# A change to a kernel

A Trainium2 kernel in raw Bass. Each change is traced through the code before it is run; then its result is given, and at the end why.

## The inputs

From the reference program:

~~~python
kernel_name = 'mk_decoder_postln_d4_seqx_r8_2b7f1e'
~~~

The reference program's inputs, by name, type and shape:

~~~text
x: float32 [8, 56, 256]
ctx_512: float32 [8, 1500, 64]
L0_attn_Wq: float32 [256, 2048]
L0_attn_Wk: float32 [256, 1024]
L0_attn_Wv: float32 [256, 1024]
L0_attn_Wg: float32 [256, 8]
L0_attn_Wc: float32 [2048, 256]
L0_attn_bc: float32 [256]
L0_xattn_Wq: float32 [2048, 256]
L0_xattn_w_kc_q: float32 [16, 128, 192]
L0_xattn_w_kc_kv: float32 [16, 128, 64]
L0_xattn_W_qr: float32 [16, 192, 64]
L0_xattn_W_kr: float32 [16, 64, 64]
L0_xattn_Wo: float32 [256, 2048]
L0_ffn_w_router: float32 [256, 128]
L0_ffn_w_gate: float32 [256, 1024]
L0_ffn_w_up: float32 [256, 1024]
L0_ffn_w_down: float32 [128, 256]
L0_ffn_amplitudes: float32 [128, 8, 2]
L0_ffn_expert_scale: float32 [128]
L0_ffn_shared_w_gate: float32 [256, 256]
L0_ffn_shared_w_up: float32 [256, 256]
L0_ffn_shared_w_down: float32 [256, 256]
L1_attn_q_weight: float32 [256, 256]
L1_attn_k_weight: float32 [256, 256]
L1_attn_v_weight: float32 [256, 256]
L1_attn_o_weight: float32 [256, 256]
L1_attn_q_bias: float32 [256]
L1_attn_k_bias: float32 [256]
L1_attn_v_bias: float32 [256]
L1_attn_o_bias: float32 [256]
L1_xattn_Wq: float32 [256, 256]
L1_xattn_Wkv_expand: float32 [512, 64]
L1_xattn_Wout: float32 [256, 256]
L1_ffn_router_w: float32 [16, 256]
L1_ffn_router_bias: float32 [16]
L1_ffn_Wu: float32 [16, 256, 128]
L1_ffn_Wg: float32 [16, 256, 128]
L1_ffn_Wd: float32 [16, 128, 256]
L1_ffn_Su: float32 [1, 256, 256]
L1_ffn_Sg: float32 [1, 256, 256]
L1_ffn_Sd: float32 [1, 256, 256]
L2_attn_q_w: float32 [256, 256]
L2_attn_kv_w: float32 [128, 256]
L2_attn_c_w: float32 [256, 256]
L2_xattn_Wq: float32 [2048, 256]
L2_xattn_w_kc_q: float32 [16, 128, 192]
L2_xattn_w_kc_kv: float32 [16, 128, 64]
L2_xattn_W_qr: float32 [16, 192, 64]
L2_xattn_W_kr: float32 [16, 64, 64]
L2_xattn_Wo: float32 [256, 2048]
L2_ffn_gate_w: float32 [8, 256]
L2_ffn_w_gate: float32 [8, 128, 256]
L2_ffn_w_up: float32 [8, 128, 256]
L2_ffn_w_down: float32 [8, 256, 128]
L2_ffn_sh_gate: float32 [256, 256]
L2_ffn_sh_up: float32 [256, 256]
L2_ffn_sh_down: float32 [256, 256]
L2_ffn_se_gate_w: float32 [1, 256]
L3_attn_norm_w: float32 [256]
L3_attn_wq: float32 [2048, 256]
L3_attn_wk: float32 [2048, 256]
L3_attn_wv: float32 [2048, 256]
L3_attn_wo: float32 [256, 2048]
L3_attn_qA: float32 [16, 256]
L3_attn_qB: float32 [2048, 16]
L3_attn_kA: float32 [16, 256]
L3_attn_kB: float32 [2048, 16]
L3_attn_vA: float32 [16, 256]
L3_attn_vB: float32 [2048, 16]
L3_attn_oA: float32 [16, 2048]
L3_attn_oB: float32 [256, 16]
L3_xattn_Wq: float32 [2048, 256]
L3_xattn_w_kc_q: float32 [16, 128, 192]
L3_xattn_w_kc_kv: float32 [16, 128, 64]
L3_xattn_W_qr: float32 [16, 192, 64]
L3_xattn_W_kr: float32 [16, 64, 64]
L3_xattn_Wo: float32 [256, 2048]
L3_ffn_router_w: float32 [8, 256]
L3_ffn_wg: float32 [8, 256, 176]
L3_ffn_wu: float32 [8, 256, 176]
L3_ffn_wd: float32 [8, 176, 256]
L3_ffn_sg: float32 [256, 352]
L3_ffn_su: float32 [256, 352]
L3_ffn_sd: float32 [352, 256]
~~~

## The kernel

This version passes the check below. Parts that the changes do not touch are left out, as marked.

~~~python
import concourse.bass as bass
from concourse import mybir
from contextlib import ExitStack
F32 = mybir.dt.float32
ALU = mybir.AluOpType
ACT = mybir.ActivationFunctionType
AX = mybir.AxisListType
B, T, D = 8, 56, 256
TP = 64
NT = B * T
J = B // 2
KT = D // 128
# ... lines 13 to 17 left out
        self.handle = handle
        self.base = 0
        self.n = 0
    def next(self):
        self.n += 1
        return self.handle, 1
    def at(self, k):
        return self.base + k
    def last(self):
        return self.base + self.n
class Core:
    def __init__(self, nc, ctx, dram):
        self.nc, self.ctx, self.dram = nc, ctx, dram
        sb = lambda name, shape: ctx.enter_context(nc.sbuf_tensor(name, shape, F32))
        self.arena = sb("arena", [128, ARENA])
        self.x_tok = sb("x_tok", [128, J, D])
        self.x_feat = sb("x_feat", [128, KT, B, TP])
# ... lines 35 to 55 left out
    def sem(self, name):
        return Sem(self.ctx.enter_context(self.nc.semaphore(name)))
    def stage_sem(self):
        if self.taken == len(self.shared):
            self.shared.append(self.sem("stage_%d" % self.taken))
        self.taken += 1
        sem = self.shared[self.taken - 1]
        sem.base, sem.n = sem.base + sem.n, 0
        return sem
    def load(self, eng, group, items):
        if group not in self.loaded:
            self.loaded[group] = self.sem("load_" + group)
        for name, dst in items:
# ... lines 69 to 72 left out
            for to, src in halves:
                eng.dma_start(to, src).then_inc(self.loaded[group].handle, 16)
                self.loaded[group].n += 16
class Stage:
# ... lines 77 to 82 stand in the diff
        self.var_ready = c.stage_sem()
        self.std_ready = c.stage_sem()
        self.factored = c.stage_sem()
        self.normed_dve = c.stage_sem()
        self.normed_act = c.stage_sem()
        self.x_turned = c.stage_sem()
        self.summed, self.groups, self.by_act = True, [range(J)], [0, 1]
        self.order = (0, 2, 1, 3)
        self.rms, self.rms_ready, self.dest = None, None, c.x_tok
# ... lines 92 to 97 stand in the diff
        c.nc.tensor.matmul(c.ps[:, bank, 0:cols], c.ident[:], rhs[:, 0:cols], start=True, stop=True, skip_group_check=True)
# ... lines 99 to 117 left out
def norm_factors(c, s, dve, js):
# ... lines 119 to 123 left out
    if any(j in s.by_act for j in js):
        c.nc.vector.scalar_tensor_tensor(out=c.shift[:, a:b], in0=c.mv[:, a:b, 0], scalar=-1.0, in1=c.rstd[:, a:b],
                                         op0=ALU.mult, op1=ALU.mult).then_inc(*s.factored.next())
def norm_apply(c, s, j):
    c.nc.vector.tensor_scalar(s.dest[:, j, :], y_of(c, s, j) if s.summed else c.x_tok[:, j, :], c.mv[:, j, 0:1],
                              c.rstd[:, j:j + 1], ALU.subtract, ALU.mult).then_inc(*s.normed_dve.next())
def turned(c, s, j):
    return c.ps[:, s.turn_at[j], 0:D].rearrange("p (k b t) -> p k b t", k=KT, b=2)
def norm_vector(c, s, dve, last, groups=None):
# ... lines 133 to 140 left out
def norm_out(c, s, dve):
    for j in range(J):
        if j not in s.by_act:
            dve.wait_ge(s.x_turned.handle, s.x_turned.at(s.order.index(j) + 1))
            if s.rms is not None:
# ... lines 146 to 155 stand in the diff
        a, b = js[0], js[-1] + 1
        act.wait_ge(s.var_ready.handle, s.var_ready.at(b))
        if s.rms is None:
            c.nc.scalar.activation(c.std[:, a:b], c.mv[:, a:b, 1], ACT.Sqrt, bias=c.eps[:]).then_inc(*s.std_ready.next())
        else:
            c.nc.scalar.activation(c.std[:, a:b], c.mv[:, a:b, 1], ACT.Sqrt, bias=c.eps2[:, 0:1], scale=1.0 + 1e-6).then_inc(*s.std_ready.next())
            c.nc.scalar.activation(c.std2[:, a:b], c.mv[:, a:b, 1], ACT.Sqrt, bias=c.eps2[:, 1:2], scale=0.25).then_inc(*s.act_chain.next())
# ... lines 163 to 165 left out
        for j in mine:
            c.nc.scalar.activation(s.dest[:, j, :], y_of(c, s, j) if s.summed else c.x_tok[:, j, :], ACT.Identity,
                                   bias=c.shift[:, j:j + 1], scale=c.rstd[:, j:j + 1]).then_inc(*s.normed_act.next())
# ... lines 169 to 184 stand in the diff
    for k in range(KT):
# ... lines 186 to 223 left out
def l0_attention(c, prefetch):
# ... lines 225 to 254 left out
    out_act = s.sem("copied_act")
    out_dve = s.sem("copied_dve")
# ... lines 257 to 267 left out
    def copied(eng, n):
        if n >= 0:
            done = out_act if n % 2 else out_dve
            eng.wait_ge(done.handle, done.at(n // 2 + 1))
    def copy_out(n):
# ... lines 273 to 278 left out
        if kind == "context":
# ... lines 280 to 294 stand in the diff
                nc.gpsimd.memset(yT[i][:, :, :, T:TP], 0.0).then_inc(*padded.next())
# ... lines 296 to 299 left out
            for g in range(GH):
# ... lines 301 to 303 left out
                for h in range(2):
                    nc.gpsimd.tensor_tensor(diag[g % 2][:, h], c.ident[0:2 * T, 0:2 * T].unsqueeze(1).broadcast_to([2 * T, J, 2 * T]),
# ... lines 306 to 311 stand in the diff
                    m = nc.tensor.matmul(c.ps[:, 0, j * GH:(j + 1) * GH], c.x_feat[:, k, 2 * j:2 * j + 2, :],
                                         wg[:, k, :], start=(k == 0), stop=(k == KT - 1))
            m.then_inc(*gates_in.next())
            for n, (kind, i) in enumerate(banks):
# ... lines 316 to 328 left out
                for k in range(KT):
                    if kind == "v":
                        m = nc.tensor.matmul(c.ps[:, 2 + n % 6, :], c.x_feat[:, k, i // 2 * 2:i // 2 * 2 + 2, :],
                                             wv[:, k, (i % 2) * 512:(i % 2 + 1) * 512],
                                             start=(k == 0), stop=(k == KT - 1))
                    else:
                        w = wk if kind == "k" else wq
                        m = nc.tensor.matmul(c.ps[:, 2 + n % 6, 0:NT], w[:, k, i * HD:(i + 1) * HD],
                                             c.x_feat[:, k, :, 0:T], start=(k == 0), stop=(k == KT - 1))
# ... lines 338 to 404 left out
# ... lines 405 to 410 stand in the diff
# ... lines 411 to 413 left out
            for n in range(1, NB, 2):
                act.wait_ge(projected.handle, projected.at(n + 1))
                nc.scalar.copy(*copy_out(n)).then_inc(*out_act.next())
# ... lines 417 to 422 left out
            def squares(g):
# ... lines 424 to 426 left out
                nc.scalar.activation(square[g % 2], c.ps[:, 6 + g % 2, 0:NT], ACT.Square, scale=HD ** -0.5).then_inc(*squared.next())
            squares(0)
            for g in range(GH):
# ... lines 430 to 432 left out
                for h in range(2):
                    if g > 0:
                        act.wait_ge(y_in.handle, y_in.at(2 * g - 1 + h))
                    nc.scalar.copy(rnorm[:, h], c.ps[:, 4 + h, 0:NT]).then_inc(*rn_in.next())
# ... lines 437 to 442 stand in the diff
# ... lines 443 to 448 left out
            nc.vector.scalar_tensor_tensor(out=lg2, in0=lg3, scalar=-2.0, in1=lg, op0=ALU.mult, op1=ALU.add).then_inc(*lg_in.next())
# ... lines 450 to 456 left out
            nc.vector.tensor_tensor(masked, lg.rearrange("p j g -> p g j").unsqueeze(3).broadcast_to([128, GH, J, T]),
                                         tri.rearrange("p (a b t) -> p a b t", a=1, b=1).broadcast_to([128, GH, J, T]),
                                         ALU.mult).then_inc(*masked_in.next())
            dve.wait_ge(masked_in.handle, masked_in.last())
            for n in range(0, NB, 2):
                dve.wait_ge(projected.handle, projected.at(n + 1))
                nc.vector.tensor_copy(*copy_out(n)).then_inc(*out_dve.next())
                if n in ROTATE_AT:
# ... lines 465 to 471 left out
                    for lo, hi in ((0, LC // 2), (LC // 2, 0)):
                        nc.vector.tensor_tensor(flipped[:, :, :, lo:lo + LC // 2], x[:, :, :, hi:hi + LC // 2],
                                                sn[:, :, :, lo:lo + LC // 2], ALU.mult).then_inc(*s.dve_chain.next())
                    dve.wait_ge(s.dve_chain.handle, s.dve_chain.last())
                    nc.vector.tensor_tensor(x, x, co, ALU.mult).then_inc(*s.dve_chain.next())
# ... lines 477 to 482 left out
            nc.vector.tensor_tensor(g3, g3, causal.unsqueeze(1).broadcast_to([128, GH * J, T]), ALU.mult).then_inc(*s.dve_chain.next())
            dve.wait_ge(s.dve_chain.handle, s.dve_chain.last())
            g4 = gate.rearrange("p (g j o t) -> p g j o t", g=GH, j=J, o=1)
            def weights(g):
# ... lines 487 to 489 left out
                nc.vector.tensor_tensor(a[g % 2].rearrange("p (j r t) -> p j r t", j=J, r=2),
                                             square[g % 2].rearrange("p (j r t) -> p j r t", j=J, r=2),
                                             g4[:, g].broadcast_to([128, J, 2, T]), ALU.mult).then_inc(*a_in.next())
# ... lines 493 to 536 left out
def cross_attention(c, name, o, rope, now, prefetch):
# ... lines 538 to 584 left out
    def parts(u):
        if u == SPLIT:
            return [(0, 0, 0, 64), (1, 1, 0, 64), (0, 1, 64, 128), (1, 0, 64, 128)]
# ... lines 588 to 596 stand in the diff
            sp.wait_ge(lat_in.handle, lat_in.at(4 * NH // 2))
# ... lines 598 to 603 stand in the diff
# ... lines 604 to 615 left out
                    nc.gpsimd.tensor_copy(ctxT[rows, 2 * j + e, at + lo:at + hi], held[i % 2][rows, lo:hi]).then_inc(*ct_in.next())
# ... lines 617 to 622 stand in the diff
            def wide(g):
# ... lines 624 to 641 left out
            def first(h):
                if h >= 2:
                    pe.wait_ge(hk_in.handle, hk_in.at(h - 1))
                for k in range(KT):
                    m = nc.tensor.matmul(c.ps[:, 2 + h % 2, 0:NT], wq[:, k, h, :], c.x_feat[:, k, :, 0:T],
# ... lines 647 to 828 left out
            norm_turn(c, s, pe, 3)
# ... lines 830 to 835 stand in the diff
                for r in range(2):
                    for e in range(2):
                        nc.scalar.copy(q2[e * 64:(e + 1) * 64, :, (2 * p + r + 8 * e) % NH, :],
                                       valid(c.ps[r * 64:(r + 1) * 64, 6 + p % 2, 0:NT])[:, e::2, :]).then_inc(*lat_in.next())
            if rope:
                for h in range(NH + 2):
                    if h < NH:
# ... lines 843 to 845 left out
                        nc.scalar.copy(qhk[h % 2], c.ps[:, 2 + h % 2, 0:NT]).then_inc(*hk_in.next())
                    if h % 2 == 1 and h >= 3:
                        place(h // 2 - 1)
            else:
                for t in range(6):
                    if t < 4:
# ... lines 852 to 854 left out
                        nc.scalar.copy(kz[t % 2].rearrange("p h d -> p (h d)"), c.ps[:, 2 + t % 2, 0:256]).then_inc(*kz_in.next())
# ... lines 856 to 865 left out
            def copy_turned(i, k, r):
                done = turned_hi if r else turned_lo
                act.wait_ge(done.handle, done.at(3 * i + k + 1))
                nc.scalar.copy(pT[i % 2][:, r, 8 * k:8 * k + 8, :],
# ... lines 870 to 879 left out
# ... lines 880 to 885 stand in the diff
# ... lines 886 to 890 left out
            if rope:
                wide_out(0)
                for h in range(NH):
# ... lines 894 to 897 left out
                    for e, f in ((0, 0), (1, 1), (0, 1), (1, 0)):
                        src = e if f == 0 else 1 - e
                        dve.wait_ge(big_mm.handle, big_mm.at(2 * h + 1 + src))
                        nc.vector.tensor_tensor(valid(prod[h % 2][2 * e + f]), valid(c.ps[0:DH, 4 + src, 0:NT]),
                                                tab[:, 2 * e + f, :].unsqueeze(1).broadcast_to([DH, B, T]),
                                                ALU.mult).then_inc(*prod_in.next())
# ... lines 904 to 925 left out
            def divide(i, e):
                dve.wait_ge(recip[e].handle, recip[e].at(i + 1))
                nc.vector.tensor_scalar(probs[i % 2][e], probs[i % 2][e], inv[:, i % 4, e:e + 1], None,
                                        ALU.mult).then_inc(*normed[e].next())
# ... lines 930 to 973 left out
def feed_forward(c, name, f, now, prefetch, store=None, meanwhile=None):
    nc, s = c.nc, Stage(c, name)
    kind, E, last = name[:2], f.experts, store is not None
# ... lines 977 to 983 left out
        s.rms, s.dest = c.at(23900, 2), c.at(W, 1024).rearrange("p (j n) -> p j n", j=J)
# ... lines 985 to 1010 left out
    def of_chunk(n):
        k = f.chunks[n][2]
        a, b = (min((128 * k + p) // f.width, experts - 1) for p in (0, 127))
# ... lines 1014 to 1022 stand in the diff
            if last:
# ... lines 1024 to 1029 stand in the diff
            nc.gpsimd.memset(cand[:, :, E:E + 8], -3.0e38).then_inc(*padded.next())
            nc.gpsimd.memset(top8, -3.0e38).then_inc(*padded.next())
            pool.wait_ge(padded.handle, padded.at(5))
            for i, n in enumerate(weighted):
# ... lines 1034 to 1036 left out
                for step, (e, rows) in enumerate(of_chunk(n)):
# ... lines 1038 to 1041 left out
                    nc.gpsimd.partition_broadcast(tile[0:rows], wideT[e // 4][row:row + 1], channels=rows).then_inc(
# ... lines 1043 to 1048 stand in the diff
                    m = nc.tensor.matmul(c.ps[:, 7, j * f.cols:(j + 1) * f.cols], c.x_feat[:, k, 2 * j:2 * j + 2, :],
# ... lines 1050 to 1054 left out
            def gate_up(n):
# ... lines 1056 to 1058 left out
                for i, w in enumerate((wg, wu)):
                    for k in range(KT):
                        m = nc.tensor.matmul(c.ps[0:m_, bank(n) + i, 0:NT], w[:, k, n * 128:n * 128 + m_],
                                             c.x_feat[:, k, :, 0:T], start=(k == 0), stop=(k == KT - 1))
# ... lines 1063 to 1102 left out
# ... lines 1103 to 1108 stand in the diff
            if f.cols > E:
                act.wait_ge(expin.handle, expin.at(2))
                nc.scalar.activation(small[:, 24:28].rearrange("p (j o) -> p j o", j=J),
                                          c.ps[:, 7, 0:J * f.cols].rearrange("p (j e) -> p j e", j=J)[:, :, E:E + 1],
                                          ACT.Exp, scale=-1.0).then_inc(*exped.next())
# ... lines 1114 to 1120 left out
                act.wait_ge(silu_in.handle, silu_in.last())
# ... lines 1122 to 1127 stand in the diff
            spr = lambda ap: ap.unsqueeze(2).broadcast_to([128, J, E])
            if mixing:
                amp = c.at(f.extra, 16)
                scale = c.at(f.extra + 16, 1)
                V.tensor_tensor(amp, amp, amp, ALU.mult).then_inc(*s.dve_chain.next())
# ... lines 1133 to 1141 left out
                V.tensor_scalar(mix[:, 0:8], mix[:, 0:8], mix[:, 8:9], scale, ALU.mult, ALU.mult).then_inc(*s.dve_chain.next())
# ... lines 1143 to 1146 left out
            def gated(n):
# ... lines 1148 to 1154 left out
                if n in weighted:
                    V.tensor_tensor(sl, up, sl, ALU.mult).then_inc(*s.dve_chain.next())
# ... lines 1157 to 1159 left out
                    V.tensor_tensor(h, valid(tiles[i % len(tiles)][0:m_]), valid(sl), ALU.mult).then_inc(*hid_in.next())
                else:
                    V.tensor_tensor(h, valid(up), valid(sl), ALU.mult).then_inc(*hid_in.next())
# ... lines 1163 to 1178 left out
            if mixing:
# ... lines 1180 to 1183 left out
                V.tensor_tensor(ex, ex, spr(small[:, 4:8]), ALU.mult).then_inc(*s.dve_chain.next())
# ... lines 1185 to 1240 left out
    def __init__(self, c, s, base, hd, scale, mask, v_at=None, residual_in=None, part_at=None):
        self.residual_in = residual_in
        s.y, s.turn_at, s.idle_bank = [(2, 0), (2, 1), (3, 0), (3, 1)], (0, 1, 4, 5), 6
        self.c, self.s, self.hd, self.nm, self.scale, self.mask = c, s, hd, 32 // hd, scale, mask
# ... lines 1245 to 1256 left out
        self.ctx = c.at(o + 6144, 1024).rearrange("p (j n) -> p j n", j=J)
# ... lines 1258 to 1436 left out
def quantise(c, s, dve, tm_in, tmax_in, src, res, cb, small, cb_in, done):
# ... lines 1438 to 1470 left out
    for m in range(7):
        V.scalar_tensor_tensor(out=thr, in0=t1, scalar=2.0 ** (m - 7), in1=cmax, op0=ALU.mult, op1=ALU.is_lt).then_inc(*s.dve_chain.next())
        dve.wait_ge(s.dve_chain.handle, s.dve_chain.last())
        V.scalar_tensor_tensor(out=fac, in0=thr, scalar=1.0, in1=fac, op0=ALU.add, op1=ALU.mult).then_inc(*s.dve_chain.next())
        dve.wait_ge(s.dve_chain.handle, s.dve_chain.last())
    V.tensor_tensor(sc, t1, fac, ALU.mult).then_inc(*s.dve_chain.next())
    dve.wait_ge(s.dve_chain.handle, s.dve_chain.last())
    V.tensor_scalar(sc, sc, 1.0 / 7.0, 1e-9, ALU.mult, ALU.max).then_inc(*s.dve_chain.next())
# ... lines 1479 to 1481 left out
    V.tensor_tensor(r3, r3, spread(inv), ALU.mult).then_inc(*s.dve_chain.next())
# ... lines 1483 to 1487 left out
    V.tensor_tensor(r3, r3, spread(sc), ALU.mult).then_inc(*done.next())
    dve.wait_ge(done.handle, done.last())
WQ4_AT = 24908
def quantise_weights(c, s, dve, step):
# ... lines 1492 to 1498 left out
    elif step == 1:
        V.tensor_scalar(wsc[:, 0:8], wsc[:, 0:8], 1.0 / 7.0, 1e-9, ALU.mult, ALU.max).then_inc(*s.dve_chain.next())
        dve.wait_ge(s.dve_chain.handle, s.dve_chain.last())
        V.reciprocal(wsc[:, 8:16], wsc[:, 0:8]).then_inc(*s.dve_chain.next())
    elif step == 2:
        V.tensor_tensor(wq4, w, wsc[:, 8:16].unsqueeze(2).broadcast_to([128, 8, D]), ALU.mult).then_inc(*s.dve_chain.next())
# ... lines 1505 to 1508 left out
    elif step == 5:
        V.tensor_tensor(wq4, wq4, wsc[:, 0:8].unsqueeze(2).broadcast_to([128, 8, D]), ALU.mult).then_inc(*s.dve_chain.next())
    dve.wait_ge(s.dve_chain.handle, s.dve_chain.last())
def l1_attention(c, now, prefetch):
# ... lines 1513 to 1536 left out
    tm, tmax = small[:, small_at:small_at + CH], small[:, small_at + CH:small_at + 2 * CH]
# ... lines 1538 to 1550 stand in the diff
            for n in range(2):
# ... lines 1552 to 1554 left out
                if n == 0:
                    at.sums(pool)
                    pool.wait_ge(at.eighths.handle, at.eighths.last())
                    pool.wait_ge(at.turned.handle, at.turned.at(4 * at.nm))
                    nc.gpsimd.memset(resP[:, :, :, T:TP], 0.0).then_inc(*at.padded.next())
# ... lines 1560 to 1565 stand in the diff
                    for o in range(2):
# ... lines 1567 to 1603 left out
                    project_out(c, s, j, resP[:, k, 2 * j:2 * j + 2, :], wqT[:, 3, k, :], k == KT - 1)
# ... lines 1605 to 1610 stand in the diff
            act.wait_ge(cb_in.handle, cb_in.at(1))
# ... lines 1612 to 1625 left out
            for i in range(2):
                for r in range(2):
                    nc.scalar.copy(at.v[r * TP:(r + 1) * TP, 2 * i:2 * i + 2, r, :],
# ... lines 1629 to 1633 left out
            act.wait_ge(at.turned.handle, at.turned.at(4 * at.nm))
            nc.scalar.copy(cbP[:, :, :, 0:T].rearrange("p k b t -> p (k b) t"),
                           cbx.rearrange("p (a t) -> p a t", t=T)).then_inc(*cbp_in.next())
# ... lines 1637 to 1642 stand in the diff
                V.tensor_copy(valid(src[:, k * NT:(k + 1) * NT]), c.x_feat[:, k, :, 0:T]).then_inc(*s.dve_chain.next())
# ... lines 1644 to 1647 left out
            for k in range(KT):
                dve.wait_ge(proj.handle, proj.at(k + 1))
                for m in range(at.nm):
                    V.tensor_scalar(at.k[:, m, k, :, 0:T], valid(c.ps[:, 2 + k, 0:NT]), bias[:, 2 + k:3 + k],
                                         c.heads8[:, m:m + 1], ALU.add, ALU.mult).then_inc(*at.k_in.next())
# ... lines 1653 to 1669 left out
def l1_cross(c, now, prefetch):
# ... lines 1671 to 1674 left out
    lat = c.at(5632, 512, 64).rearrange("p (b t) -> p b t", b=B)
# ... lines 1676 to 1692 stand in the diff
                    m = nc.tensor.matmul(c.ps[:, 2 + m_, 0:NT], wq[:, k, m_ * 128:(m_ + 1) * 128],
                                         c.x_feat[:, k, :, 0:T], start=(k == 0), stop=(k == KT - 1))
# ... lines 1695 to 1704 left out
# ... lines 1705 to 1710 stand in the diff
                nc.scalar.copy(at.q[:, k, :, 0:T], valid(c.ps[:, 2 + k, 0:NT])).then_inc(*at.q_in.next())
            for k in range(KT):
                act.wait_ge(proj.handle, proj.at(2 + k + 1))
                for m in range(at.nm):
                    nc.scalar.activation(at.k[:, m, k, :, 0:T], valid(c.ps[:, 4 + k, 0:NT]), ACT.Copy,
                                              scale=c.heads16[:, m:m + 1]).then_inc(*at.k_in.next())
            act.wait_ge(proj.handle, proj.at(5))
            for i in range(2):
                for r in range(2):
                    nc.scalar.copy(at.v[r * TP:(r + 1) * TP, 2 * i:2 * i + 2, r, :],
                       c.ps[r * TP:(r + 1) * TP, 6 + i, :].rearrange("p (g n) -> p g n", g=2)).then_inc(*at.v_in.next())
            at.scalar(act)
# ... lines 1723 to 1728 stand in the diff
def L2_ATTN_LOADS(c):
    return [("L2a_W", c.at(32500, 5 * 512)), ("L2a_Wo", c.at(35060, 512)), ("L2a_rope", c.at(35572, 2 * T)),
            ("causal_add2", c.at(35684, T))]
def l2_attention(c, now, prefetch):
# ... lines 1733 to 1737 left out
    at = SmallHeads(c, s, 16384, 16, 0.25, mask)
# ... lines 1739 to 1755 stand in the diff
                for k in range(KT):
                    m = nc.tensor.matmul(c.ps[:, n, 0:NT], w[:, w_, k, m_ * 128:(m_ + 1) * 128],
                                         c.x_feat[:, k, :, 0:T], start=(k == 0), stop=(k == KT - 1))
                m.then_inc(*proj.next())
            pe.wait_ge(rotated.handle, rotated.at(2))
            for g in range(4):
                m = value_tile(c, c.ps[:, g // 2, (g % 2) * D:(g % 2 + 1) * D], [c.x_feat[:, k] for k in range(KT)],
# ... lines 1763 to 1765 left out
            output_of(c, s, at, pe, wo)
# ... lines 1767 to 1772 stand in the diff
                for m in range(at.nm):
                    nc.scalar.activation(at.k[:, m, k, :, 0:T], valid(turned_k[k]), ACT.Copy,
                                              scale=c.heads16[:, m:m + 1]).then_inc(*at.k_in.next())
            act.wait_ge(proj.handle, proj.at(9))
            for i in range(2):
                for r in range(2):
                    nc.scalar.copy(at.v[r * TP:(r + 1) * TP, 2 * i:2 * i + 2, r, :],
                       c.ps[r * TP:(r + 1) * TP, i, :].rearrange("p (g n) -> p g n", g=2)).then_inc(*at.v_in.next())
            at.scalar(act)
# ... lines 1782 to 1787 stand in the diff
                dve.wait_ge(proj.handle, proj.at(2 * n + 2))
                for i in range(2):
                    V.tensor_tensor(valid(prod[i]), valid(c.ps[:, 2 * n + i, 0:NT]),
                                         tab[:, i, :].unsqueeze(1).broadcast_to([128, B, T]), ALU.mult).then_inc(*s.dve_chain.next())
# ... lines 1792 to 1806 left out
def l3_attention(c, now, prefetch):
# ... lines 1808 to 1829 left out
    q_mm, k_mm, prod_in, qk_in, scored, shifted, exped, p_in, turned, pt_in, y_mm, y_in, out_mm = (
        s.sem(x) for x in ("q_mm", "k_mm", "prod_in", "qk_in", "scored", "shifted", "exped", "p_in", "turned",
# ... lines 1832 to 1840 left out
    def lora_target(i, r):
        if i < 3:
            r = (r % 2) * 4 + r // 2 if i == 2 else r
            return w[i].rearrange("p (k n) -> p k n", k=KT)[:, r // 4, (r % 4) * 512:(r % 4 + 1) * 512]
# ... lines 1845 to 1859 stand in the diff
                nc.gpsimd.memset(p[i][:, :, T:TP], 0.0).then_inc(*padded.next())
            pool.wait_ge(padded.handle, padded.at(6))
            for n in range(2 * NH):
# ... lines 1863 to 1865 left out
                nc.gpsimd.tensor_tensor(valid(b), valid(b), tab[:, 1, :].unsqueeze(1).broadcast_to([128, B, T]),
                                        ALU.mult).then_inc(*turned_in.next())
# ... lines 1868 to 1871 left out
                dst = q[h % 2][:, :, 0:T] if n % 2 == 0 else kk[h % 2]
# ... lines 1873 to 1878 stand in the diff
# ... lines 1879 to 1934 left out
            def turn(h):
# ... lines 1936 to 1940 left out
                t.then_inc(*turned.next())
# ... lines 1942 to 1972 left out
# ... lines 1973 to 1978 stand in the diff
                nc.scalar.copy(v[:, g, r * 512:(r + 1) * 512], c.ps[:, v_bank(n), :]).then_inc(*v_act.next())
            def swap(h, i):
# ... lines 1981 to 1984 left out
                for e in range(2):
                    lo, hi = e * 64, (1 - e) * 64
                    nc.scalar.copy(prod[2 * i + 1][lo:lo + 64], c.ps[hi:hi + 64, 2 + i, 0:NT]).then_inc(*swapped.next())
            for h in range(NH + 2):
# ... lines 1989 to 1991 left out
                if h >= 2:
                    g = h - 2
                    act.wait_ge(turned.handle, turned.at(g + 1))
                    if g >= 2:
                        act.wait_ge(y_mm.handle, y_mm.at(g - 1))
                    nc.scalar.copy(pT[g % 2].rearrange("p g q -> p (g q)"), c.ps[:, 5, 0:256]).then_inc(*pt_in.next())
                if 1 <= h <= NH:
                    g = h - 1
                    act.wait_ge(shifted.handle, shifted.at(g + 1))
                    nc.scalar.activation(p[g % 2][:, :, 0:T], p[g % 2][:, :, 0:T], ACT.Exp, scale=HD ** -0.5).then_inc(*exped.next())
                if h >= 2:
# ... lines 2003 to 2006 left out
                    for r in range(2):
                        nc.scalar.copy(yT[g % 2].rearrange("p (a r e) t -> p r a e t", r=2, e=2)[:, r, :, :, 0:T],
                                            c.ps[:, 6 + r, 0:4 * T].rearrange("p (a e t) -> p a e t", a=2, e=2)).then_inc(*y_in.next())
# ... lines 2010 to 2015 stand in the diff
            for j in range(J):
                V.tensor_scalar(c.x_tok[:, j, :], y_of(c, s, j), c.mv[:, j, 0:1], c.rstd2[:, j:j + 1], ALU.subtract,
                                ALU.mult).then_inc(*doubled.next())
            dve.wait_ge(c.loaded["L3_attn"].handle, 16 * c.expect["L3_attn"])
            done = [0] * 4
            for i, r in folds:
# ... lines 2022 to 2024 left out
                V.scalar_tensor_tensor(out=t, in0=c.ps[:, lora_bank(i, r), :], scalar=1.0 / 16, in1=t,
                                       op0=ALU.mult, op1=ALU.add).then_inc(*lora_in.next())
            dve.wait_ge(c.loaded["L3_small"].handle, 16 * 3)
            dve.wait_ge(padded.handle, padded.at(6))
            def rotate(n):
# ... lines 2030 to 2033 left out
                V.tensor_tensor(valid(prod[2 * i]), valid(c.ps[:, 2 + i, 0:NT]),
                                tab[:, 0, :].unsqueeze(1).broadcast_to([128, B, T]), ALU.mult).then_inc(*prod_in.next())
            def shift(h):
                dve.wait_ge(scored.handle, scored.at(h + 1))
                if h - 1 > 0:
                    dve.wait_ge(turned.handle, turned.at(h - 1))
# ... lines 2040 to 2046 left out
            def divide(h):
# ... lines 2048 to 2053 left out
                V.tensor_tensor(r, r, small[:, 24:28].unsqueeze(2).broadcast_to([128, J, T]), ALU.mult).then_inc(*p_in.next())
# ... lines 2055 to 2083 left out
def decoder_program(nc, dram, out):
    with ExitStack() as ctx:
# ... lines 2086 to 2095 left out
        def stage_l0_attn():
            l0_attention(c, lambda sp: c.load(sp, "L0_xattn_first", pick(x0, "Wqr", "Wkr", "Wq")))
        def stage_l0_x():
# ... lines 2099 to 2101 left out
        def stage_l0_ffn():
# ... lines 2103 to 2107 left out
        def stage_l1_attn():
            l1_attention(c, [], nothing)
        def stage_l1_x():
            l1_cross(c, [], lambda sp: c.load(sp, "L1_ffn", pick(
                fl["L1_ffn"], "down", "router", "extra")))
        def stage_l1_ffn():
# ... lines 2114 to 2128 left out
        def stage_l3_x():
            cross_attention(c, "L3_xattn", X3_AT, False, [("L3_xattn_next", pick(x3, "Wq")), ("L3_xattn_last", pick(x3, "kckv", "Wo"))],
# ... lines 2131 to 2136 stand in the diff
def lay_out(i, np):
    f = lambda n: np.asarray(i[n])
# ... lines 2139 to 2150 left out
    out["x_feat"] = xf.reshape(128, -1)
    ctx = f("ctx_512")
    out["ctx"] = np.ascontiguousarray(ctx.reshape(J, 2, LP, LT, LC).transpose(2, 0, 3, 1, 4).reshape(LP, -1))
# ... lines 2154 to 2269 left out
~~~

## The check

Each version is built for the chip and then run in the instruction-level simulator with its race detector on. The run must end, and the outputs must be finite and agree with the reference within bounds. A version can fail by a data race, a semaphore race, a deadlock, NaN or inf, wrong values, a read of memory that it has not written, or a refusal by the build. The simulator fills memory that was never written with NaN and refuses most reads of bytes that still belong to an earlier tile. The race detector takes semaphore waits and drains, with what follows from them, as order. Queue order serves between TensorE's matmuls and transposes, except in the row-tile case below; on another engine it does not order a compute instruction's write after an earlier compute instruction's read, whatever the distance. It also counts as data races, when nothing orders them, two engines on one PSUM bank and 32-partition quadrant, reads included; two matmuls from different row tiles of one tiling mode into one bank and quadrant; and two Pool instructions in which different Q7 cores both read or both write the same 16 partitions, the cores being counted from each operand's start partition. A wait on an engine's compute instruction covers its earlier compute instructions. Most reads of SBUF or PSUM bytes last written under another tensor's name are refused, padding included.

## Change 1, to the kernel above

~~~diff
--- before.py
+++ after.py
@@ -77,6 +77,7 @@
     def __init__(self, c, name):
         self.c, self.name = c, name
         c.taken = 0
+        self.copied_dve, self.copied_act = c.stage_sem(), c.stage_sem()
         self.dve_chain = c.stage_sem()
         self.act_chain = c.stage_sem()
         self.y_done = c.stage_sem()
@@ -92,6 +93,10 @@
         self.y, self.turn_at, self.idle_bank = [(0, 0), (0, 1), (1, 0), (1, 1)], (2, 3, 5, 6), 7
     def sem(self, what):
         return self.c.stage_sem()
+    def begin(self, eng):
+        if self.copied_dve.base:
+            eng.wait_ge(self.copied_dve.handle, self.copied_dve.base)
+            eng.wait_ge(self.copied_act.handle, self.copied_act.base)
 def keep_busy(c, bank, n, rhs=None, cols=512):
     rhs = c.ctx_feat[:, 0, :] if rhs is None else rhs
     for _ in range(n):
@@ -146,10 +151,9 @@
                 dve.wait_ge(c.loaded["L3_small"].handle, 16 * 3)
                 for k in range(KT):
                     c.nc.vector.tensor_scalar(c.x_feat[:, k, 2 * j:2 * j + 2, :], turned(c, s, j)[:, k], s.rms[:, k:k + 1], None,
-                                              ALU.mult).then_inc(*s.dve_chain.next())
+                                              ALU.mult).then_inc(*s.copied_dve.next())
                 continue
-            c.nc.vector.tensor_copy(c.x_feat[:, :, 2 * j:2 * j + 2, :], turned(c, s, j)).then_inc(*s.dve_chain.next())
-    dve.wait_ge(s.dve_chain.handle, s.dve_chain.last())
+            c.nc.vector.tensor_copy(c.x_feat[:, :, 2 * j:2 * j + 2, :], turned(c, s, j)).then_inc(*s.copied_dve.next())
 def norm_scalar(c, s, act, last):
     c.nc.scalar.activation(c.warm[:], c.eps[:], ACT.Sqrt).then_inc(*s.act_chain.next())
     for n, js in enumerate(s.groups):
@@ -169,16 +173,16 @@
     act.wait_ge(s.std_ready.handle, s.std_ready.last())
     if last:
         return
+    act.wait_ge(s.act_chain.handle, s.act_chain.last())
     for j in s.by_act:
         act.wait_ge(s.x_turned.handle, s.x_turned.at(s.order.index(j) + 1))
         if s.rms is not None:
             act.wait_ge(c.loaded["L3_small"].handle, 16 * 3)
             for k in range(KT):
                 c.nc.scalar.activation(c.x_feat[:, k, 2 * j:2 * j + 2, :], turned(c, s, j)[:, k], ACT.Copy,
-                                       scale=s.rms[:, k:k + 1]).then_inc(*s.act_chain.next())
+                                       scale=s.rms[:, k:k + 1]).then_inc(*s.copied_act.next())
             continue
-        c.nc.scalar.copy(c.x_feat[:, :, 2 * j:2 * j + 2, :], turned(c, s, j)).then_inc(*s.act_chain.next())
-    act.wait_ge(s.act_chain.handle, s.act_chain.last())
+        c.nc.scalar.copy(c.x_feat[:, :, 2 * j:2 * j + 2, :], turned(c, s, j)).then_inc(*s.copied_act.next())
 def norm_turn(c, s, pe, j):
     done, mates = (s.normed_act, s.by_act) if j in s.by_act else (s.normed_dve, [i for i in range(J) if i not in s.by_act])
     pe.wait_ge(done.handle, done.at(mates.index(j) + 1))
@@ -280,15 +284,18 @@
             j, g = i // (LT // 4), i % (LT // 4)
             return c.ctx_feat[:, j, g * 4 * LP:(g + 1) * 4 * LP], bank[:, 0:4 * LP]
         return v[:, i // 2, (i % 2) * 512:(i % 2 + 1) * 512], bank
-    with nc.Block(no_gpsimd_drain=True) as block:
+    block = c.block
+    if True:
         @block.sync
         def _(sp):
+            s.begin(sp)
             for group, items in L0_LOADS(c):
                 c.load(sp, group, items)
             sp.wait_ge(projected.handle, projected.at(NB))
             prefetch(sp)
         @block.gpsimd
         def _(pool):
+            s.begin(pool)
             nc.gpsimd.memset(kT[:, :, :, T:TP], 0.0).then_inc(*padded.next())
             pool.wait_ge(rotated.handle, rotated.at(J))
             for i in range(2):
@@ -306,6 +313,7 @@
                                             rsum[:, :, h].unsqueeze(2).broadcast_to([2 * T, J, 2 * T]), ALU.mult).then_inc(*diag_in.next())
         @block.tensor
         def _(pe):
+            s.begin(pe)
             pe.wait_ge(c.loaded["L0_start"].handle, c.loaded["L0_start"].n)
             for j in range(J):
                 for k in range(KT):
@@ -405,6 +413,7 @@
             norm_tensor(c, s, pe, False)
         @block.scalar
         def _(act):
+            s.begin(act)
             act.wait_ge(lg_in.handle, lg_in.at(1))
             nc.scalar.activation(lg2, lg2, ACT.Exp, scale=-1.0).then_inc(*lg_exp.next())
             act.wait_ge(lg_exp.handle, lg_exp.last())
@@ -437,6 +446,7 @@
             norm_scalar(c, s, act, False)
         @block.vector
         def _(dve):
+            s.begin(dve)
             nc.vector.memset(c.eps[:], 1e-5).then_inc(*s.dve_chain.next())
             nc.vector.memset(c.eps2[:, 0:1], 1e-11).then_inc(*s.dve_chain.next())
             nc.vector.memset(c.eps2[:, 1:2], 0.25e-5).then_inc(*s.dve_chain.next())
@@ -588,9 +598,11 @@
         return [(0, 0, 0, 128), (1, 1, 0, 128)] if u < SPLIT else [(1, 0, 0, 128), (0, 1, 0, 128)]
     def placed(i):
         return 2 * (i + 1) + 2 * ((i + UNITS - SPLIT) // UNITS)
-    with nc.Block(no_gpsimd_drain=True) as block:
+    block = c.block
+    if True:
         @block.sync
         def _(sp):
+            s.begin(sp)
             for group, items in now:
                 c.load(sp, group, items)
             sp.wait_ge(wide_in.handle, wide_in.at(4))
@@ -598,6 +610,7 @@
             prefetch(sp)
         @block.gpsimd
         def _(pool):
+            s.begin(pool)
             nc.gpsimd.memset(ctxT[:, :, HALF:HALF + TP - T], 0.0).then_inc(*padded.next())
             if rope:
                 for h in range(NH):
@@ -617,6 +630,7 @@
             pool.wait_ge(ct_in.handle, ct_in.last())
         @block.tensor
         def _(pe):
+            s.begin(pe)
             def arrived(group):
                 pe.wait_ge(c.loaded[name + group].handle, 16 * c.expect[name + group])
             arrived("_first")
@@ -830,6 +844,7 @@
             keep_busy(c, s.idle_bank, 1, None, 256)
         @block.scalar
         def _(act):
+            s.begin(act)
             nc.scalar.activation(c.warm[:], c.eps[:], ACT.Exp).then_inc(*s.act_chain.next())
             def place(p):
                 act.wait_ge(lat_mm.handle, lat_mm.at(p + 1))
@@ -880,6 +895,7 @@
             norm_scalar(c, s, act, False)
         @block.vector
         def _(dve):
+            s.begin(dve)
             def wide_out(g):
                 for r in range(2):
                     dve.wait_ge(wide_mm[r].handle, wide_mm[r].at(g + 1))
@@ -1014,9 +1030,11 @@
         return [(b, 128)] + ([(a, f.width * (a + 1) - 128 * k)] if a != b else [])
     def bank(n):
         return 2 + 3 * (n % 2)
-    with nc.Block(no_gpsimd_drain=True) as block:
+    block = c.block
+    if True:
         @block.sync
         def _(sp):
+            s.begin(sp)
             if now:
                 c.load(sp, name + "_late", now)
             prefetch(sp)
@@ -1024,6 +1042,7 @@
                 norm_store(c, s, sp, store)
         @block.gpsimd
         def _(pool):
+            s.begin(pool)
             for i in range(2):
                 nc.gpsimd.memset(hid[i][:, :, T:TP], 0.0).then_inc(*padded.next())
             nc.gpsimd.memset(mixed if mixing else comb, 0.0).then_inc(*padded.next())
@@ -1043,6 +1062,7 @@
                         *(bc_in if step + 1 == len(of_chunk(n)) else bc_half).next())
         @block.tensor
         def _(pe):
+            s.begin(pe)
             pe.wait_ge(c.loaded[name].handle, 16 * c.expect[name])
             for j in range(J):
                 for k in range(KT):
@@ -1103,6 +1123,7 @@
             norm_tensor(c, s, pe, last)
         @block.scalar
         def _(act):
+            s.begin(act)
             act.wait_ge(expin.handle, expin.at(1))
             nc.scalar.activation(ex, ex, ACT.Exp).then_inc(*exped.next())
             act.wait_ge(exped.handle, exped.last())
@@ -1122,6 +1143,7 @@
             norm_scalar(c, s, act, last)
         @block.vector
         def _(dve):
+            s.begin(dve)
             V = nc.vector
             dve.wait_ge(c.loaded[name].handle, 16 * c.expect[name])
             dve.wait_ge(padded.handle, padded.at(5))
@@ -1538,13 +1560,16 @@
     def spread_bias(act):
         nc.scalar.copy(cbx.rearrange("p (n l) -> p n l", l=CL),
                        cb.unsqueeze(2).broadcast_to([128, KT * CH, CL])).then_inc(*cbx_in.next())
-    with nc.Block(no_gpsimd_drain=True) as block:
+    block = c.block
+    if True:
         @block.sync
         def _(sp):
+            s.begin(sp)
             c.load(sp, "L1_attn", now)
             prefetch(sp)
         @block.gpsimd
         def _(pool):
+            s.begin(pool)
             at.pool(pool)
             nc.gpsimd.memset(vT[:, :, :, T:TP], 0.0).then_inc(*at.padded.next())
             pool.wait_ge(at.padded.handle, at.padded.at(at.padded.n))
@@ -1560,6 +1585,7 @@
                     nc.gpsimd.memset(cbP[:, :, :, T:TP], 0.0).then_inc(*at.padded.next())
         @block.tensor
         def _(pe):
+            s.begin(pe)
             pe.wait_ge(c.loaded["L1_attn"].handle, 16 * c.expect["L1_attn"])
             for w_ in range(4):
                 for k in range(KT):
@@ -1605,6 +1631,7 @@
             norm_tensor(c, s, pe, False)
         @block.scalar
         def _(act):
+            s.begin(act)
             for w_ in range(4):
                 act.wait_ge(wt_mm.handle, wt_mm.at(w_ + 1))
                 nc.scalar.copy(wqT[:, w_].rearrange("p k n -> p (k n)"), c.ps[:, 2 + w_, :]).then_inc(*wt_in.next())
@@ -1637,6 +1664,7 @@
             norm_scalar(c, s, act, False)
         @block.vector
         def _(dve):
+            s.begin(dve)
             V = nc.vector
             dve.wait_ge(c.loaded["L1_attn"].handle, 16 * c.expect["L1_attn"])
             for k in range(KT):
@@ -1676,17 +1704,21 @@
     mask = c.at(37700, T)
     at = SmallHeads(c, s, 15360, 16, 0.25, mask, 0)
     proj = s.sem("proj")
-    with nc.Block(no_gpsimd_drain=True) as block:
+    block = c.block
+    if True:
         @block.sync
         def _(sp):
+            s.begin(sp)
             c.load(sp, "L1_xattn", now)
             prefetch(sp)
         @block.gpsimd
         def _(pool):
+            s.begin(pool)
             at.pool(pool)
             at.sums(pool)
         @block.tensor
         def _(pe):
+            s.begin(pe)
             pe.wait_ge(c.loaded["L1_xattn"].handle, 16 * c.expect["L1_xattn"])
             for m_ in range(2):
                 for k in range(KT):
@@ -1705,6 +1737,7 @@
             norm_tensor(c, s, pe, False)
         @block.scalar
         def _(act):
+            s.begin(act)
             act.wait_ge(at.padded.handle, at.padded.at(at.pads))
             for k in range(KT):
                 act.wait_ge(proj.handle, proj.at(k + 1))
@@ -1723,6 +1756,7 @@
             norm_scalar(c, s, act, False)
         @block.vector
         def _(dve):
+            s.begin(dve)
             dve.wait_ge(c.loaded["L1_xattn"].handle, 16 * c.expect["L1_xattn"])
             at.vector(dve)
             norm_vector(c, s, dve, False)
@@ -1739,17 +1773,21 @@
     prod = [c.at(at.end + i * NT, NT) for i in range(2)]
     turned_k = [c.at(at.end + (2 + i) * NT, NT) for i in range(2)]
     proj, rotated = s.sem("proj"), s.sem("rotated")
-    with nc.Block(no_gpsimd_drain=True) as block:
+    block = c.block
+    if True:
         @block.sync
         def _(sp):
+            s.begin(sp)
             c.load(sp, "L2_attn", now)
             prefetch(sp)
         @block.gpsimd
         def _(pool):
+            s.begin(pool)
             at.pool(pool)
             at.sums(pool)
         @block.tensor
         def _(pe):
+            s.begin(pe)
             pe.wait_ge(c.loaded["L2_attn"].handle, 16 * c.expect["L2_attn"])
             for n in range(8):
                 w_, m_ = (1 - n // 4) * 2 + n % 2, n // 2 % 2
@@ -1767,6 +1805,7 @@
             norm_tensor(c, s, pe, False)
         @block.scalar
         def _(act):
+            s.begin(act)
             act.wait_ge(at.padded.handle, at.padded.at(at.pads))
             for k in range(KT):
                 act.wait_ge(rotated.handle, rotated.at(k + 1))
@@ -1782,6 +1821,7 @@
             norm_scalar(c, s, act, False)
         @block.vector
         def _(dve):
+            s.begin(dve)
             V = nc.vector
             dve.wait_ge(c.loaded["L2_attn"].handle, 16 * c.expect["L2_attn"])
             for n in range(4):
@@ -1845,15 +1885,18 @@
         return w[3][:, r * 512:(r + 1) * 512]
     def v_bank(n):
         return (6, 7, 4, 5)[n % 4]
-    with nc.Block(no_gpsimd_drain=True) as block:
+    block = c.block
+    if True:
         @block.sync
         def _(sp):
+            s.begin(sp)
             c.load(sp, "L3_attn", now)
             sp.wait_ge(v_mm.handle, v_mm.at(16))
             sp.wait_ge(lora_in.handle, lora_in.at(len(folds)))
             prefetch(sp)
         @block.gpsimd
         def _(pool):
+            s.begin(pool)
             for i in range(2):
                 nc.gpsimd.memset(q[i][:, :, T:TP], 0.0).then_inc(*padded.next())
                 nc.gpsimd.memset(yT[i][:, :, T:TP], 0.0).then_inc(*padded.next())
@@ -1873,6 +1916,7 @@
                 nc.gpsimd.tensor_tensor(dst, valid(a), valid(b), ALU.subtract).then_inc(*qk_in.next())
         @block.tensor
         def _(pe):
+            s.begin(pe)
             pe.wait_ge(c.loaded["L3_attn"].handle, 16 * c.expect["L3_attn"])
             def lora(i, r):
                 rows = slice(32 * i, 32 * i + 32)
@@ -1973,6 +2017,7 @@
             norm_tensor(c, s, pe, False)
         @block.scalar
         def _(act):
+            s.begin(act)
             for n in range(16):
                 r, g = n // 4, n % 4
                 act.wait_ge(v_mm.handle, v_mm.at(n + 1))
@@ -2010,6 +2055,7 @@
             norm_scalar(c, s, act, False)
         @block.vector
         def _(dve):
+            s.begin(dve)
             V = nc.vector
             V.reciprocal(c.rstd2[:], c.std2[:]).then_inc(*s.dve_chain.next())
             dve.wait_ge(s.dve_chain.handle, s.dve_chain.last())
@@ -2131,6 +2177,7 @@
                             lambda sp: c.load(sp, "L3_ffn", pick(fl["L3_ffn"], "router", "gate", "up")))
         def stage_l3_ffn():
             feed_forward(c, "L3_ffn", spec["L3_ffn"], pick(fl["L3_ffn"], "down"), nothing, out)
+        c.block = ctx.enter_context(nc.Block(no_gpsimd_drain=True))
         for run in (stage_l0_attn, stage_l0_x, stage_l0_ffn, stage_l1_attn, stage_l1_x, stage_l1_ffn,
                     stage_l2_attn, stage_l2_x, stage_l2_ffn, stage_l3_attn, stage_l3_x, stage_l3_ffn):
             run()
~~~

### Trace

1. Hunks in diff order.
- `Stage.__init__`: takes `copied_dve` and `copied_act` first, so they sit at shared indices 0 and 1; all other stage semaphores move up by two.
- `Stage.begin`: two waits, on the bases of those semaphores.
- `norm_out`: the DVE copies into `x_feat` increment `copied_dve`; the closing `dve_chain` wait goes.
- `norm_scalar`: the `act_chain` wait moves before the copies; the copies increment `copied_act`; the closing wait goes.
- `l0_attention`, `cross_attention`, `feed_forward`, `l1_attention`, `l1_cross`, `l2_attention`, `l3_attention`: the own `nc.Block` is replaced by `c.block`, and each of the five engine bodies opens with `s.begin`.
- `decoder_program`: one Block is entered before the twelve stages. No buffer, bank, shape or address changes.

2. Values of the new semaphores. `c.taken = 0` precedes the two `stage_sem()` calls, so every stage takes indices 0 and 1 for them, and no other name ever does. First stage: base 0, n 0, so `if self.copied_dve.base` is false and nothing waits. With `by_act` [0, 1], DVE copies j = 2 and 3 and ACT copies j = 0 and 1, so each n is 2. Second stage: `sem.base + sem.n` gives base 2 for each. `begin` waits for 2 and 2, exactly the totals. A middle stage repeats this with the accumulated sums. In a stage with `s.rms` set, each j makes KT = 2 increments, so that stage adds 4 and 4, and the next base includes them. The last stage, L3_ffn, has `last` true; `norm_scalar` returns before its copies, and no later `begin` needs them. The counts close.

3. Are the bases known when `begin` is traced? They need the bodies to run at decoration. `stage_sem` folds n into base at the next `Stage`, while the bodies fill n. If bodies were held until the single Block ended, bases would stay 0. The library code is not printed, nor is whether a Block accepts a second body for one engine. The printed text shows neither a delay nor a refusal, so the verdict cannot rest on one.

4. Could `begin` deadlock? Stage k+1 waits only for increments of stage k, which every engine's stream holds earlier. DVE and ACT wait for their own earlier copies, which need `x_turned` from PE's stage k, and PE's stage k precedes its stage k+1 `begin`. SP in stage k waits for stage semaphores such as `projected.at(NB)`, issued by PE in stage k. No arrow points forward.

5. What does `begin` cover on each engine? A wait on an engine's compute instruction covers its earlier compute instructions. Reaching the `copied_dve` total covers all DVE work of the stage, and `copied_act` all ACT work. The copies wait for `x_turned.at(s.order.index(j) + 1)`; order (0, 2, 1, 3) puts j = 3 at the fourth turn, so PE is covered up to that transpose. Pool is covered only through consumers of its results. In four of the seven stage functions the pool work ends so: `diag_in` in L0, `ct_in` in cross attention, `bc_in` in the feed-forward, `qk_in` in L3. Each is an operand of the stage's result; the consumer waits lie partly in omitted lines.

6. PE work after the last transpose: `norm_turn(c, s, pe, 3)` then `keep_busy(c, s.idle_bank, 1, None, 256)`. It writes `s.idle_bank`, which is 7 by default and 6 in cross attention and with `SmallHeads`, and reads `ident` and `ctx_feat`. Can another engine reach bank 7 in the next stage before it finishes? In L0_ffn the first bank 7 reads use router logits, made by PE matmuls `c.ps[:, 7, ...]`, later on the same queue. The Trainium skill's TensorE page says MATMULs start and complete in program order, so the signal for the logits covers the filler. In L3_attn the DVE begins with `y_of(c, s, j)`, in banks 0 and 1 of the default list, not 7. `ctx_feat` is filled in L0 and the printed later stages do not rewrite it. For bank 7, likely closed, though partly on omitted lines.

7. PSUM copies against the next stage. The turns sit in banks 2, 3, 5, 6 (or 2, 3, 5, 7 in cross attention, or 0, 1, 4, 5 with `SmallHeads`). PE's next stage may open in bank 2, as `c.ps[:, 2 + w_, :]` in L1 does. `s.begin(pe)` waits for both copy totals first, so neither a collision nor an overwrite of unread transposes can occur. The same waits order the `x_feat` writes before PE's and DVE's reads, including `V.tensor_copy(..., c.x_feat[:, k, :, 0:T])` in L1.

8. Does the lost final wait in `norm_out` expose a DVE hazard? The next DVE body waits for `copied_dve.base`, covering the copies and earlier `dve_chain` instructions. L3's `V.reciprocal(c.rstd2[:], c.std2[:])` reads ACT's `std2`; `begin` has waited for `copied_act`, after it. On ACT, `c.warm` is written in `norm_scalar`, and the next write, `activation(c.warm[:], c.eps[:], ACT.Exp)`, follows the moved `act_chain` wait. That wait now precedes the copies, which lose nothing because they use `copied_act`.

9. DMA reuse of the arena. `s.begin(sp)` precedes `c.load(sp, ...)`, so `now` loads cannot overwrite bytes that PE, ACT or DVE still read from stage k. `s.rms` at 23900 is read by the copies themselves, so it is covered. Prefetches keep their old in-stage waits, and their readers wait on `c.loaded`. A late SP only delays those readers.

10. Shared stage semaphores change their incrementing engine between stages. Can stage k+1 add to one before stage k's total is in? PE, DVE and ACT increments of stage k precede the copy totals; each new increment follows `begin`. Pool increments do too where a consumer waits for the last one. `padded.at(5)` in the feed-forward is all 2 + 1 + 1 + 1 memsets; L3's own `padded.at(6)` is 3 per i.

11. SP and Pool waits are a sharper question. SP in L0 waits for `projected.at(NB)`, and the copies do not wait for SP. Another engine in stage k+1 may increment the same handle while SP has not passed. The value never falls, and the NB increments are all ordered before any later one through `x_turned`, the copies and `begin`. The set that first satisfies the wait is therefore always the same. The same holds for `wide_in.at(4)`, `lat_in` and Pool's `ct_in.last()`. No different increment can meet the wait first. A detector that also demanded order between the wait and later increments would object; this is the remaining risk.

12. Semaphore count: two more shared handles. The Trainium skill gives 256 per core. L3 names 13 in the printed tuple plus 11 of the stage and a few more, far below, though the total of load semaphores is not printed.

13. Weighing: no fault is met on the printed lines. The riskiest new access is next-stage PE writing bank 2 while ACT or DVE may still read a transpose there; `s.begin(pe)` with both copy totals closes it. Next come Pool tails in omitted lines (a data race) and SP's lagging waits (a semaphore race). The forecast is that the version passes.

Verdict before the run: it passes the check (chance of passing: 73 in 100).

### Result

The version passed the check.

## Why change 1 passed

A near version failed with a data race:

~~~text
RaceCondition: Single-core race (core 0)
WRITE(arena) without proper synchronization with prior op WRITE(arena) which is Pool instruction #7, but this WRITE is only synchronized with Pool instructions through #4. The current op is SDMA packets on HWDGE queue of SP (qSPDynamicHW) engines 0,1,2,3,4,5,6,7,8,9,10,11,12,13,14,15 (#24 on engine 0).
Prior Instruction I-81 :  PL Memset out=[dt.float32@arena_set+35128:[[37800, 128], [64, 16], [1, 8]]] mode=Const constant=0  update:S[stage_13]++1
[cut]
~~~

From that version to this one (the hunks that bear on the fault; 26 others are left out):

~~~diff
--- before.py
+++ after.py
@@ -78,4 +78,5 @@
         self.c, self.name = c, name
         c.taken = 0
+        self.copied_dve, self.copied_act = c.stage_sem(), c.stage_sem()
         self.dve_chain = c.stage_sem()
         self.act_chain = c.stage_sem()
@@ -93,4 +94,8 @@
     def sem(self, what):
         return self.c.stage_sem()
+    def begin(self, eng):
+        if self.copied_dve.base:
+            eng.wait_ge(self.copied_dve.handle, self.copied_dve.base)
+            eng.wait_ge(self.copied_act.handle, self.copied_act.base)
 def keep_busy(c, bank, n, rhs=None, cols=512):
     rhs = c.ctx_feat[:, 0, :] if rhs is None else rhs
@@ -147,8 +152,7 @@
                 for k in range(KT):
                     c.nc.vector.tensor_scalar(c.x_feat[:, k, 2 * j:2 * j + 2, :], turned(c, s, j)[:, k], s.rms[:, k:k + 1], None,
-                                              ALU.mult).then_inc(*s.dve_chain.next())
+                                              ALU.mult).then_inc(*s.copied_dve.next())
                 continue
-            c.nc.vector.tensor_copy(c.x_feat[:, :, 2 * j:2 * j + 2, :], turned(c, s, j)).then_inc(*s.dve_chain.next())
-    dve.wait_ge(s.dve_chain.handle, s.dve_chain.last())
+            c.nc.vector.tensor_copy(c.x_feat[:, :, 2 * j:2 * j + 2, :], turned(c, s, j)).then_inc(*s.copied_dve.next())
 def norm_scalar(c, s, act, last):
     c.nc.scalar.activation(c.warm[:], c.eps[:], ACT.Sqrt).then_inc(*s.act_chain.next())
@@ -176,8 +181,7 @@
             for k in range(KT):
                 c.nc.scalar.activation(c.x_feat[:, k, 2 * j:2 * j + 2, :], turned(c, s, j)[:, k], ACT.Copy,
-                                       scale=s.rms[:, k:k + 1]).then_inc(*s.act_chain.next())
+                                       scale=s.rms[:, k:k + 1]).then_inc(*s.copied_act.next())
             continue
-        c.nc.scalar.copy(c.x_feat[:, :, 2 * j:2 * j + 2, :], turned(c, s, j)).then_inc(*s.act_chain.next())
-    act.wait_ge(s.act_chain.handle, s.act_chain.last())
+        c.nc.scalar.copy(c.x_feat[:, :, 2 * j:2 * j + 2, :], turned(c, s, j)).then_inc(*s.copied_act.next())
 def norm_turn(c, s, pe, j):
     done, mates = (s.normed_act, s.by_act) if j in s.by_act else (s.normed_dve, [i for i in range(J) if i not in s.by_act])
@@ -594,4 +603,5 @@
         @block.sync
         def _(sp):
+            s.begin(sp)
             for group, items in now:
                 c.load(sp, group, items)
@@ -1021,4 +1035,5 @@
         @block.sync
         def _(sp):
+            s.begin(sp)
             if now:
                 c.load(sp, name + "_late", now)
@@ -1546,8 +1565,10 @@
         @block.sync
         def _(sp):
+            s.begin(sp)
             c.load(sp, "L1_attn", now)
             prefetch(sp)
         @block.gpsimd
         def _(pool):
+            s.begin(pool)
             at.pool(pool)
             nc.gpsimd.memset(vT[:, :, :, T:TP], 0.0).then_inc(*at.padded.next())
@@ -1685,12 +1709,15 @@
         @block.sync
         def _(sp):
+            s.begin(sp)
             c.load(sp, "L1_xattn", now)
             prefetch(sp)
         @block.gpsimd
         def _(pool):
+            s.begin(pool)
             at.pool(pool)
             at.sums(pool)
         @block.tensor
         def _(pe):
+            s.begin(pe)
             pe.wait_ge(c.loaded["L1_xattn"].handle, 16 * c.expect["L1_xattn"])
             for m_ in range(2):
@@ -1749,12 +1778,15 @@
         @block.sync
         def _(sp):
+            s.begin(sp)
             c.load(sp, "L2_attn", now)
             prefetch(sp)
         @block.gpsimd
         def _(pool):
+            s.begin(pool)
             at.pool(pool)
             at.sums(pool)
         @block.tensor
         def _(pe):
+            s.begin(pe)
             pe.wait_ge(c.loaded["L2_attn"].handle, 16 * c.expect["L2_attn"])
             for n in range(8):
@@ -1856,4 +1890,5 @@
         @block.sync
         def _(sp):
+            s.begin(sp)
             c.load(sp, "L3_attn", now)
             sp.wait_ge(v_mm.handle, v_mm.at(16))
~~~

With one Block for all twelve stages, no block end separates a stage's loads from the previous stage's last work. The weak place is SP. It runs ahead of the compute engines, and `c.load` writes arena addresses that earlier stages used. `s.begin(sp)` before each stage's load keeps this right. It waits for both copy totals, which follow `x_turned`, so PE's transposes and the Pool results that PE, DVE or ACT waited for are covered.

The near version had the one Block but no `begin`, and the final copies still counted on `dve_chain` and `act_chain`. Its message shows an SP DMA write to `arena` ordered with Pool only through #4, while the Pool memset #7, counted on `stage_13`, wrote the same bytes. Which load it was is not named; likely it was one issued at a stage's start or by a prefetch of an earlier stage with no adequate wait. In the kernel before the change, the end of each stage's `nc.Block` stood between them.

The deciding rule is the check's: semaphore waits and drains, with what follows from them, are order. The DMA page agrees that any semaphore wait for a DMA happens on the issuing sequencer before dispatch, which is where `s.begin(sp)` stands.

On a chip. No chip run of this version is shown, and a pass in the simulator leaves that open.

The trace in hindsight. The forecast was right. Steps 5 and 9 decided it: the copy totals reach Pool through consumers, and `s.begin(sp)` precedes the loads. Step 9 listed only bytes that "PE, ACT or DVE still read", whereas the near run's fault was a Pool write; step 13 ranked PE's bank 2 above it and kept Pool only as a remaining doubt. Steps 5 and 10 rested partly on omitted consumer waits, step 3 on unseen Block behaviour, and step 12 on an unprinted total. The pass settles for this checker the Pool tails, SP's lagging waits in step 11, repeated bodies on one Block and the semaphore count.

To carry over. When per-stage blocks are merged into one, check for each queue that runs ahead, above all SP's loads into a reused arena, which wait covers the previous stage's last access on every engine, Pool memsets included.
